# A change to a kernel

A Trainium2 kernel in Tile for eight cores. Each change is traced through the code before it is run; then its result is given, and at the end why.

## The inputs

From the reference program:

~~~python
kernel_name = 'mk_pixart_resid_d1_seqx_r4_3f8715'
~~~

The reference program's inputs, by name, type and shape, before any split over the cores:

~~~text
x: bfloat16 [16, 128, 256]
ctx_1024: bfloat16 [16, 128, 256]
condB_tau: bfloat16 [16]
fside_BxS2_0: bfloat16 [16, 128]
L0_xcond_Wq: bfloat16 [256, 256]
L0_xcond_bq: bfloat16 [256]
L0_xcond_Wk: bfloat16 [256, 256]
L0_xcond_bk: bfloat16 [256]
L0_xcond_Wv: bfloat16 [256, 256]
L0_xcond_bv: bfloat16 [256]
L0_xcond_Wo: bfloat16 [256, 256]
L0_xcond_bo: bfloat16 [256]
L0_ffn_W1: bfloat16 [8, 256, 1024]
L0_ffn_b1: bfloat16 [8, 1024]
L0_ffn_W2: bfloat16 [8, 1024, 256]
L0_ffn_b2: bfloat16 [8, 256]
L0_ffn_Wr: bfloat16 [256, 8]
L0_ffn_br: bfloat16 [8]
~~~

## The kernel

This version passes the check below.

~~~python
import concourse.bass as bass
from concourse import mybir
from concourse.libnrt import PhysicalAddress, get_dma_mask_from_physical, logical_to_physical_core_id
BF = mybir.dt.bfloat16
F32 = mybir.dt.float32
F16 = mybir.dt.float16
I32 = mybir.dt.int32
U32 = mybir.dt.uint32
AF = mybir.ActivationFunctionType
OP = mybir.AluOpType
AX = mybir.AxisListType
ET = mybir.EngineType
def input_shard_spec():
    c = ("core_a", "core_b", "hbm")
    return {
        "x": (c, None, None),
        "ctx_1024": (c, None, None),
        "condB_tau": (c,),
        "fside_BxS2_0": (c, None),
    }
def kernel(tc, ins, outs):
    nc = tc.nc
    with (
        tc.sbuf_pool(name="const", bufs=1) as cp,
        tc.sbuf_pool(name="work", bufs=2) as wp,
        tc.tile_pool(name="ps", bufs=1, space=bass.MemoryType.PSUM) as pp,
        tc.manual_schedule(engines={ET.PE, ET.DVE, ET.Activation, ET.Pool, ET.SP}),
    ):
        body(tc, nc, ins, outs[0], cp, wp, pp)
def body(tc, nc, ins, out, cp, wp, pp):
    nbuf = {"A": 2, "B": 3, "C": 2, "D": 1}
    def psum(tag, shape, dt=F32):
        return pp.tile(shape, dt, name="ps" + tag, tag=tag, bufs=nbuf[tag])
    def sb(name, shape, dt=BF):
        return cp.tile(shape, dt, name=name)
    vcopy = nc.vector.tensor_copy
    acopy = nc.scalar.copy
    mm = nc.tensor.matmul
    def zero(eng, ap):
        eng.memset(ap.bitcast(U32), 0)
    x, ctx = sb("x", [128, 2, 256]), sb("ctx", [128, 2, 256])
    W = {n: sb("W" + n, [128, 2, 256]) for n in "qkvo"}
    def loadw(eng, n):
        eng.dma_start(out=W[n][:], in_=ins["L0_xcond_W" + n][:, :].rearrange("(t p) i -> p t i", p=128))
    ones = sb("ones", [128, 128])
    nc.gpsimd.memset(ones[:], 1.0)
    ident = sb("ident", [128, 128])
    nc.gpsimd.affine_select(out=ident[:], in_=ones[:], pattern=[[1, 128]], compare_op=OP.is_equal, fill=0.0, base=0, channel_multiplier=-1)
    warm = sb("warm", [128, 512])
    zero(nc.vector, warm[:])
    aug = sb("aug", [128, 2, 16, 32])
    augr = sb("augr", [128, 2, 2, 128])
    dl = sb("dl", [2, 2, 128])
    bop = sb("bop", [128, 256])
    zero(nc.gpsimd, aug[:])
    zero(nc.vector, dl[:])
    zero(nc.vector, bop[:])
    tau = sb("tau", [128, 2])
    bvb = sb("bvb", [128, 256])
    nc.sync.dma_start(out=x[:], in_=ins["x"][:, :, :].rearrange("b s d -> s b d"))
    nc.scalar.dma_start(out=ctx[:], in_=ins["ctx_1024"][:, :, :].rearrange("b s d -> s b d"))
    loadw(nc.sync, "k")
    nc.scalar.preload_act_table_set("natural_log_exp_and_others")
    loadw(nc.sync, "q")
    nc.sync.dma_start(out=tau[:], in_=ins["condB_tau"][:].unsqueeze(0).broadcast_to([128, 2]))
    nc.sync.dma_start(out=dl[1:2], in_=ins["fside_BxS2_0"][:, :].unsqueeze(0))
    nc.sync.dma_start(out=aug[0:1, 0, :, 0:16], in_=ins["L0_xcond_bq"][:].rearrange("(o h c) -> o h c", o=1, c=16))
    nc.sync.dma_start(out=aug[0:1, 1, :, 0:16], in_=ins["L0_xcond_bk"][:].rearrange("(o h c) -> o h c", o=1, c=16))
    loadw(nc.sync, "v")
    nc.sync.dma_start(out=bvb[:], in_=ins["L0_xcond_bv"][:].unsqueeze(0).broadcast_to([128, 256]))
    loadw(nc.sync, "o")
    nc.sync.dma_start(out=bop[0:1, :], in_=ins["L0_xcond_bo"][:].unsqueeze(0))
    wkT = sb("wkT", [128, 2, 16, 32])
    wqT = sb("wqT", [128, 2, 16, 32])
    zero(nc.vector, augr[:])
    nc.vector.memset(augr[0:2], 1.0)
    eps = sb("eps", [128, 1], F32)
    nc.vector.memset(eps[:], 1e-5)
    nc.gpsimd.memset(aug[0:2, :, :, 16:17], 1.0)
    nc.gpsimd.memset(aug[0:1, :, :, 16:17], 0.0)
    zero(nc.gpsimd, wkT[:])
    zero(nc.gpsimd, wqT[:])
    nc.gpsimd.tensor_scalar(augr[0:2, 1], dl[:], 0.25, None, OP.mult)
    nc.gpsimd.memset(augr[0:1, 1], 1.0)
    nc.gpsimd.tensor_scalar(augr[0:1, 0], tau[0:1, :].unsqueeze(2).broadcast_to([1, 2, 128]), 0.25, None, OP.mult)
    msp = sb("msp", [128, 8, 128])
    zero(nc.gpsimd, msp[:])
    nsel = sb("nsel", [128, 4, 128])
    nc.gpsimd.memset(nsel[:], -1.0)
    nc.gpsimd.affine_select(out=nsel[:], in_=nsel[:], pattern=[[1, 4], [0, 128]], compare_op=OP.is_equal, fill=0.0, base=0, channel_multiplier=-1)
    va = sb("va", [128, 2, 16, 17])
    for b in range(2):
        nc.gpsimd.memset(va[:, b, :, 16:17], 1.0)
    wr = sb("wr", [128, 2, 8])
    nc.gpsimd.dma_start(out=wr[:], in_=ins["L0_ffn_Wr"][:, :].rearrange("(t p) e -> p t e", p=128))
    brb = sb("brb", [128, 8])
    nc.gpsimd.dma_start(out=brb[:], in_=ins["L0_ffn_br"][:].unsqueeze(0).broadcast_to([128, 8]))
    b1r = sb("b1r", [128, 128])
    zero(nc.gpsimd, b1r[64:128])
    nc.gpsimd.dma_start(out=b1r[0:64], in_=ins["L0_ffn_b1"][:, :].rearrange("e (j p) -> (e j) p", p=128))
    b2 = sb("b2", [8, 256])
    nc.gpsimd.dma_start(out=b2[:], in_=ins["L0_ffn_b2"][:, :])
    land = [sb(f"land{b}", [128, 7, 256]) for b in range(2)]
    w1, w2 = [], []
    for e in range(8):
        a = sb(f"w1_{e}", [128, 2, 1024])
        nc.sync.dma_start(out=a[:], in_=ins["L0_ffn_W1"][e].rearrange("(k p) n -> p k n", p=128))
        w1.append(a)
        b = sb(f"w2_{e}", [128, 8, 256])
        nc.sync.dma_start(out=b[:], in_=ins["L0_ffn_W2"][e].rearrange("(j p) d -> p j d", p=128))
        w2.append(b)
    def const_regs(eng, vals):
        r = {}
        for v in vals:
            r[v] = eng.alloc_register(f"c{v}")
            eng.reg_mov(r[v], v)
        return r
    cT = const_regs(nc.tensor, (1, 2, 256))
    cA = const_regs(nc.scalar, (1, 2, 256))
    cV = const_regs(nc.vector, (1, 2, 256))
    pw_ = psum("C", [128, 512])
    for i in range(6):
        mm(pw_[:], lhsT=warm[:, 0:128], rhs=warm[:], start=True, stop=True)
    mv1 = sb("mv1", [128, 2, 2], F32)
    lv1 = sb("lv1", [128, 2], F32)
    rs1 = sb("rs1", [128, 2], F32)
    rt1 = sb("rt1", [128, 2], F32)
    xs = sb("xs", [128, 2, 256])
    for b in range(2):
        st = wp.tile([128, 6], F32, name="st")
        nc.vector.bn_stats(st[:], x[:, b, :])
        nc.vector.bn_aggr(mv1[:, b, :], st[:])
    nc.scalar.activation(lv1[:], mv1[:, :, 1], AF.Ln, bias=eps[:])
    nc.scalar.activation(rs1[:], lv1[:], AF.Exp, scale=-0.5)
    ctxT, xsT = sb("ctxT", [128, 2, 256]), sb("xsT", [128, 2, 256])
    wvT, woT = sb("wvT", [128, 2, 256]), sb("woT", [128, 2, 256])
    def transp(src, tag):
        ps = psum(tag, [128, 2, 256], BF)
        for kt in range(2):
            for t in range(2):
                nc.tensor.transpose(ps[:, kt, t * 128 : (t + 1) * 128], src[:, t, kt * 128 : (kt + 1) * 128], ident[:])
        return ps
    def pad(dst, ps, cpy):
        for kt in range(2):
            cpy(out=dst[:, kt, :, 0:16], in_=ps[:, kt, :].rearrange("p (h c) -> p h c", c=16))
    p_ctx = transp(ctx, "A")
    p_wk = transp(W["k"], "B")
    p_wq = transp(W["q"], "B")
    vcopy(out=ctxT[:], in_=p_ctx[:])
    pad(wkT, p_wk, acopy)
    nc.vector.scalar_tensor_tensor(rt1[:], rs1[:], 0.25, tau[:], OP.mult, OP.mult)
    for b in range(2):
        nc.vector.tensor_scalar(xs[:, b, :], x[:, b, :], mv1[:, b, 0:1], rt1[:, b : b + 1], OP.subtract, OP.mult)
    pad(wqT, p_wq, acopy)
    qt, kt_ = sb("qt", [128, 4, 256]), sb("kt", [128, 4, 256])
    def proj(i, wT, src, dst, o2, tag, cpy):
        ps = psum(tag, [128, 2, 256])
        for o in range(2):
            sl = slice((o2 * 2 + o) * 4, (o2 * 2 + o) * 4 + 4)
            mm(ps[:, o, :], lhsT=aug[:, i, sl, :], rhs=augr[:, i], start=True, stop=False)
            for k in range(2):
                mm(ps[:, o, :], lhsT=wT[:, k, sl, :], rhs=src[:, k, :], start=False, stop=(k == 1))
        cpy(out=dst[:, o2 * 2 : o2 * 2 + 2, :], in_=ps[:])
    p_wv = transp(W["v"], "A")
    proj(1, wkT, ctxT, kt_, 0, "B", acopy)
    p_xs = transp(xs, "D")
    vcopy(out=xsT[:], in_=p_xs[:])
    proj(1, wkT, ctxT, kt_, 1, "B", vcopy)
    acopy(out=wvT[:], in_=p_wv[:])
    proj(0, wqT, xsT, qt, 0, "B", vcopy)
    proj(0, wqT, xsT, qt, 1, "B", acopy)
    for t in land:
        zero(nc.gpsimd, t[:])
    tri = sb("tri", [128, 128])
    nc.gpsimd.affine_select(out=tri[:], in_=ones[:], pattern=[[1, 128]], compare_op=OP.is_ge, fill=0.0, base=0, channel_multiplier=-1)
    iota8 = sb("iota8", [128, 8], F32)
    nc.gpsimd.iota(iota8[:], pattern=[[1, 8]], base=0, channel_multiplier=0, allow_small_or_imprecise_dtypes=True)
    iota256 = sb("iota256", [128, 256])
    nc.gpsimd.iota(iota256[:], pattern=[[1, 256]], base=1, channel_multiplier=0, allow_small_or_imprecise_dtypes=True)
    iota512 = sb("iota512", [128, 512], F16)
    nc.gpsimd.iota(iota512[:], pattern=[[1, 512]], base=1, channel_multiplier=0, allow_small_or_imprecise_dtypes=True)
    row0 = sb("row0", [128, 128])
    zero(nc.gpsimd, row0[:])
    nc.gpsimd.memset(row0[0:1], 1.0)
    o256 = sb("o256", [128, 128])
    nc.gpsimd.memset(o256[:], 1.0 / 256.0)
    groups = [(b, j) for b in range(2) for j in range(4)]
    S, T, PO, PT, MT = {}, {}, {}, {}, {}
    def score(g, tag, l, r, dct):
        b, j = groups[g]
        ps = psum(tag, [128, 4, 128])
        rows = slice(32 * j, 32 * j + 32)
        tb = slice(b * 128, b * 128 + 128)
        for o in range(4):
            mm(ps[:, o, :], lhsT=l[rows, o, tb], rhs=r[rows, o, tb], start=(o == 0), stop=(o == 3), skip_group_check=True)
        dct[g] = ps
    def scores(g):
        score(g, "B", qt, kt_, S)
    def scoresT(g):
        score(g, "A", kt_, qt, T)
    def rowmax(g):
        with nc.allow_low_precision(reason="row max in bf16"):
            nc.vector.tensor_reduce(out=msp[:, g, 0:4], in_=S[g][:], axis=AX.X, op=OP.max)
    def turnmax(g):
        ps = psum("D", [128, 128])
        mm(ps[:], lhsT=msp[:, g, :], rhs=ident[:], start=True, stop=True)
        mt = wp.tile([128, 128], BF, name="mt", bufs=2)
        acopy(out=mt[:], in_=ps[:])
        MT[g] = mt
    def submax(g):
        for o in range(4):
            mm(T[g][:, o, :], lhsT=nsel[:, o, :], rhs=MT[g][:], start=False, stop=True, skip_group_check=True)
        pt = wp.tile([128, 4, 128], BF, name="pt", bufs=3)
        nc.scalar.activation(pt[:], T[g][:], AF.Exp)
        PT[g] = pt
    def pv(g):
        b, j = groups[g]
        if j == 0:
            PO[b] = psum("C", [128, 16, 17])
        for o in range(4):
            h = o * 4 + j
            mm(PO[b][:, h, :], lhsT=PT[g][:, o, :], rhs=va[:, b, h, :], start=True, stop=True)
    x2 = sb("x2", [128, 2, 256], F32)
    x2T = sb("x2T", [128, 2, 2, 128], F32)
    mv2 = sb("mv2", [128, 2, 2], F32)
    lv2 = sb("lv2", [128, 2], F32)
    rs2 = sb("rs2", [128, 2], F32)
    xl = sb("xl", [128, 2, 256])
    lg = sb("lg", [128, 2, 8], F32)
    mx = sb("mx", [128, 2, 8], F32)
    ix = sb("ix", [128, 2, 8], U32)
    AT, PR, PX = {}, {}, {}
    ATT = {}
    def norm(b):
        po = PO[b]
        rec = wp.tile([128, 16], F32, name="rec")
        nc.vector.reciprocal(rec[:], po[:, :, 16])
        at = wp.tile([128, 256], BF, name="at")
        nc.vector.tensor_tensor(at[:].rearrange("p (h c) -> p h c", c=16), po[:, :, 0:16], rec[:].unsqueeze(2).broadcast_to([128, 16, 16]), OP.mult)
        pt_ = psum("D", [128, 2, 128], BF)
        for k in range(2):
            nc.tensor.transpose(pt_[:, k, :], at[:, k * 128 : k * 128 + 128], ident[:])
        AT[b] = pt_
    def outproj0(b):
        pr = psum("A", [128, 256])
        mm(pr[:], lhsT=row0[:], rhs=bop[:], start=True, stop=False)
        mm(pr[:], lhsT=ident[:], rhs=x[:, b, :], start=False, stop=False)
        PR[b] = pr
    def turn(b):
        atT = wp.tile([128, 2, 128], BF, name="atT")
        vcopy(out=atT[:], in_=AT[b][:])
        ATT[b] = atT
    def outproj(b):
        for k in range(2):
            mm(PR[b][:], lhsT=ATT[b][:, k, :], rhs=woT[:, k, :], start=False, stop=(k == 1))
    def wide(b):
        px = psum("B", [128, 2, 128])
        for d in range(2):
            ds_ = slice(d * 128, d * 128 + 128)
            mm(px[:, d, :], lhsT=bop[:, ds_], rhs=row0[:], start=True, stop=False)
            mm(px[:, d, :], lhsT=x[:, b, ds_], rhs=ident[:], start=False, stop=False)
            for k in range(2):
                mm(px[:, d, :], lhsT=woT[:, k, ds_], rhs=ATT[b][:, k, :], start=False, stop=(k == 1))
        acopy(out=x2T[:, b], in_=px[:])
    def stats2(b):
        st = wp.tile([128, 6], F32, name="st")
        nc.vector.bn_stats(st[:], PR[b][:])
        nc.vector.bn_aggr(mv2[:, b, :], st[:])
        nc.scalar.activation(lv2[:, b : b + 1], mv2[:, b, 1:2], AF.Ln, bias=eps[:])
        nc.scalar.activation(rs2[:, b : b + 1], lv2[:, b : b + 1], AF.Exp, scale=-0.5)
    def logits_mm(b):
        pl = psum("B", [128, 8])
        for k in range(2):
            mm(pl[:], lhsT=x2T[:, b, k, :], rhs=wrc[:, k, :], start=(k == 0), stop=(k == 1))
        return pl
    def logits(b, pl):
        nc.vector.scalar_tensor_tensor(lg[:, b, :], pl[:], rs2[:, b : b + 1], brb[:], OP.mult, OP.add)
        nc.vector.max(mx[:, b, :], lg[:, b, :])
        nc.vector.max_index(ix[:, b, :], mx[:, b, :], lg[:, b, :])
    def ln2(b):
        nc.vector.tensor_scalar(xl[:, b, :], PR[b][:], mv2[:, b, 0:1], rs2[:, b : b + 1], OP.subtract, OP.mult)
    for b in range(2):
        ps = psum("C", [128, 256])
        for k in range(2):
            mm(ps[:], lhsT=ctxT[:, k, b * 128 : b * 128 + 128], rhs=wvT[:, k, :], start=(k == 0), stop=(k == 1))
        nc.vector.tensor_tensor(va[:, b, :, 0:16], ps[:].rearrange("p (h c) -> p h c", c=16), bvb[:].rearrange("p (h c) -> p h c", c=16), OP.add)
    for g in range(3):
        scores(g)
    scoresT(0)
    rowmax(0)
    p_wo = transp(W["o"], "A")
    turnmax(0)
    pm = psum("D", [128, 2, 8])
    for k in range(2):
        mm(pm[:, 0, :], lhsT=o256[:], rhs=wr[:, k, :], start=(k == 0), stop=(k == 1))
    wrc = sb("wrc", [128, 2, 8], F32)
    nc.vector.tensor_tensor(wrc[:], wr[:], pm[:, 0:1, :].broadcast_to([128, 2, 8]), OP.subtract)
    pb = psum("C", [128, 2, 8], BF)
    for k in range(2):
        nc.tensor.transpose(pb[:, k, :], b2[:, k * 128 : k * 128 + 128], ident[0:8, 0:8])
    b2T = sb("b2T", [128, 2, 8], F32)
    acopy(out=b2T[:], in_=pb[:])
    rowmax(1)
    for g in range(8):
        if g + 2 < 8:
            rowmax(g + 2)
        if g + 1 < 8:
            turnmax(g + 1)
        submax(g)
        if g == 0:
            acopy(out=woT[:], in_=p_wo[:])
        if g == 7:
            norm(0)
        if g >= 1:
            pv(g - 1)
        if g + 1 < 8:
            scoresT(g + 1)
        if g + 3 < 8:
            scores(g + 3)
    pv(7)
    outproj0(0)
    turn(0)
    outproj(0)
    norm(1)
    stats2(0)
    wide(0)
    outproj0(1)
    turn(1)
    outproj(1)
    wide(1)
    pl0 = logits_mm(0)
    stats2(1)
    pl1 = logits_mm(1)
    logits(0, pl0)
    ln2(0)
    logits(1, pl1)
    for b in range(2):
        acopy(out=x2[:, b, :], in_=PR[b][:])
    pwarm = psum("C", [128, 512])
    for i in range(2):
        mm(pwarm[:], lhsT=warm[:, 0:128], rhs=warm[:], start=True, stop=True)
    hot = sb("hot", [128, 2, 2, 2, 8])
    hs = sb("hs", [128, 2, 2, 8])
    io_b = iota8[:].unsqueeze(1).unsqueeze(1).broadcast_to([128, 2, 2, 8])
    ix_b = ix[:, :, 0:2].unsqueeze(3).broadcast_to([128, 2, 2, 8])
    nc.vector.tensor_tensor(hot[:, :, :, 0, :], io_b, ix_b, OP.is_equal)
    nc.vector.tensor_tensor(hs[:, :, 0], hot[:, :, 0, 0], hot[:, :, 1, 0], OP.add)
    ln2(1)
    nc.vector.tensor_tensor(hot[:, :, :, 1, :], io_b, ix_b, OP.is_gt)
    dd = sb("dd", [128, 2], F32)
    nc.vector.tensor_tensor(dd[:], mx[:, :, 1], mx[:, :, 0], OP.subtract)
    ex = sb("ex", [128, 2], F32)
    nc.scalar.activation(ex[:], dd[:], AF.Exp)
    junk = sb("junk", [128, 1], F32)
    nc.scalar.activation(junk[:], eps[:], AF.Gelu_apprx_tanh)
    pc = psum("B", [128, 4, 8])
    mm(pc[:, 2, :], lhsT=ones[:], rhs=hs[:, 0, 0], start=True, stop=False)
    mm(pc[:, 2, :], lhsT=ones[:], rhs=hs[:, 1, 0], start=False, stop=True)
    mm(pc[:, 0, :], lhsT=tri[:], rhs=hs[:, 0, 0], start=True, stop=True)
    mm(pc[:, 1, :], lhsT=tri[:], rhs=hs[:, 1, 0], start=True, stop=False)
    mm(pc[:, 1, :], lhsT=ones[:], rhs=hs[:, 0, 0], start=False, stop=True)
    ci = sb("ci", [1, 16], I32)
    nc.vector.tensor_scalar(ci[:, 0:8], pc[0:1, 2, :], 1.0, None, OP.max)
    posm = sb("posm", [128, 2, 8], F32)
    nc.vector.tensor_tensor(posm[:], pc[:, 0:2, :], hs[:, :, 0, :], OP.mult)
    why = "counts and prefix sums of 256 tokens' two experts each"
    def load(engs, lo, hi, mn, mxv):
        _, v = nc.values_load_multi_w_load_instructions(
            ci[0:1, lo:hi], engines=engs, min_val=mn, max_val=mxv, skip_runtime_bounds_check_because=why)
        return v
    for i in range(3):
        mm(pwarm[:], lhsT=warm[:, 0:128], rhs=warm[:], start=True, stop=True)
    cnt = load([ET.PE, ET.Activation], 0, 8, 1, 256)
    t1 = [nc.tensor.shape_register(3 * e) for e in range(8)]
    tb_ = [nc.tensor.shape_register(3 * e + 1) for e in range(8)]
    t2 = [nc.tensor.shape_register(3 * e + 2) for e in range(8)]
    a2 = [nc.scalar.shape_register(e) for e in range(8)]
    v1 = [nc.vector.shape_register(2 * e) for e in range(8)]
    v2 = [nc.vector.shape_register(2 * e + 1) for e in range(8)]
    def s1(c, n):
        return [(c[1], n), (c[1], c[1]), (c[1], c[1]), (c[1], c[1])]
    def s2(c, n):
        return [(c[1], n), (c[256], c[2]), (c[1], c[1]), (c[1], c[1])]
    def sbc(c, n):
        return [(0, n), (c[1], c[2]), (c[1], c[1]), (c[1], c[1])]
    pgm = sb("pgm", [128, 8, 2, 256])
    def onehot(e, engs):
        for b, eng in enumerate(engs):
            eng.tensor_scalar(pgm[:, e, b, :], iota256[:], posm[:, b, e : e + 1], None, OP.is_equal)
    yb = [sb(f"yb{i}", [128, 2, 256]) for i in range(2)]
    for t in yb:
        zero(nc.gpsimd, t[:])
    ys = sb("ys", [128, 2, 768])
    XG, H = {}, {}
    def gather(e):
        nc.tensor.move_shape([t1[e], tb_[e], t2[e]], [s1(cT, cnt[e]), sbc(cT, cnt[e]), s2(cT, cnt[e])])
        px = psum("A", [128, 2, 256])
        for k in range(2):
            for b in range(2):
                mm(px[:, k, :].shape_from_register(t1[e]), lhsT=xl[:, b, k * 128 : k * 128 + 128],
                   rhs=pgm[:, e, b, :].shape_from_register(t1[e]), start=(b == 0), stop=(b == 1))
        nc.vector.move_shape([v1[e], v2[e]], [s1(cV, cntV[e]), s2(cV, cntV[e])])
        xg = wp.tile([128, 2, 256], BF, name="xg", bufs=3)
        vcopy(out=xg[:].shape_from_register(v2[e]), in_=px[:].shape_from_register(v2[e]))
        XG[e] = xg
    def mlp1(e):
        nc.scalar.move_shape([a2[e]], [s2(cA, cnt[e])])
        h = wp.tile([128, 8, 256], BF, name="h")
        xg = XG[e]
        for j2 in range(4):
            ps = psum("BBBD"[j2], [128, 2, 256])
            c = e * 8 + j2 * 2
            mm(ps[:].shape_from_register(t2[e]), lhsT=b1r[:],
               rhs=ident[:, c : c + 2].unsqueeze(2).broadcast_to([128, 2, 256]).shape_from_register(tb_[e]),
               start=True, stop=False, skip_group_check=True)
            for jj in range(2):
                j = j2 * 2 + jj
                for k in range(2):
                    mm(ps[:, jj, :].shape_from_register(t1[e]), lhsT=w1[e][:, k, j * 128 : j * 128 + 128],
                       rhs=xg[:, k, :].shape_from_register(t1[e]), start=False, stop=(k == 1), skip_group_check=True)
            nc.scalar.activation(h[:, j2 * 2 : j2 * 2 + 2, :].shape_from_register(a2[e]), ps[:].shape_from_register(a2[e]), AF.Gelu_apprx_tanh)
        H[e] = h
    def mlp2(e):
        py = psum("C", [128, 2, 256])
        h = H[e]
        for dt in range(2):
            for j in range(8):
                mm(py[:, dt, :].shape_from_register(t1[e]), lhsT=w2[e][:, j, dt * 128 : dt * 128 + 128],
                   rhs=h[:, j, :].shape_from_register(t1[e]), start=(j == 0), stop=(j == 7))
        for dt in range(2):
            nc.vector.tensor_scalar(yb[e % 2][:, dt, :].shape_from_register(v1[e]), py[:, dt, :].shape_from_register(v1[e]), b2T[:, dt, e : e + 1], None, OP.add)
        vcopy(out=ys[:, :, bass.ds(off[e], 256)], in_=yb[e % 2][:])
    wts = sb("wts", [128, 2, 2], F32)
    pw = sb("pw", [128, 2, 512])
    sw = sb("sw", [128, 4, 2, 128])
    def weights():
        cpos = sb("cpos", [128, 2, 8], F32)
        nc.vector.tensor_tensor(cpos[:], pc[:, 0:2, 0:8], offs[:].unsqueeze(1).broadcast_to([128, 2, 8]), OP.add)
        sp4 = sb("sp4", [128, 2, 2, 8], F32)
        nc.vector.tensor_tensor(sp4[:], hot[:, :, :, 0, :], cpos[:].unsqueeze(2).broadcast_to([128, 2, 2, 8]), OP.mult)
        sp = sb("sp", [128, 2, 2], F32)
        nc.vector.tensor_reduce(out=sp[:], in_=sp4[:], axis=AX.X, op=OP.add)
        nc.vector.tensor_scalar(dd[:], ex[:], 1.0, None, OP.add)
        nc.vector.reciprocal(wts[:, :, 0], dd[:])
        nc.vector.tensor_tensor(wts[:, :, 1], ex[:], wts[:, :, 0], OP.mult)
        return sp
    def weighted(b, sp):
        pa_ = wp.tile([128, 512], BF, name="pwa")
        pb_ = wp.tile([128, 512], BF, name="pwb")
        nc.vector.tensor_scalar(pa_[:], iota512[:], sp[:, b, 0:1], wts[:, b, 0:1], OP.is_equal, OP.mult)
        nc.vector.tensor_scalar(pb_[:], iota512[:], sp[:, b, 1:2], wts[:, b, 1:2], OP.is_equal, OP.mult)
        nc.vector.tensor_tensor(pw[:, b, :], pa_[:], pb_[:], OP.add)
    def turn_weights(c2):
        pt2 = psum("A", [128, 2, 2, 128], BF)
        for c in range(2):
            for b in range(2):
                i = c2 * 2 + c
                nc.tensor.transpose(pt2[:, c, b, :], pw[:, b, i * 128 : i * 128 + 128], ident[:])
        vcopy(out=sw[:, c2 * 2 : c2 * 2 + 2], in_=pt2[:])
    VV, VP = (nc.vector, nc.vector), (nc.vector, nc.gpsimd)
    onehot(0, VV)
    onehot(1, VV)
    cntV = load([ET.DVE], 0, 8, 1, 256)
    gather(0)
    nc.vector.tensor_tensor(hs[:, :, 1], hot[:, :, 0, 1], hot[:, :, 1, 1], OP.add)
    for b in range(2):
        mm(pc[:, 3, :], lhsT=ones[:], rhs=hs[:, b, 1], start=(b == 0), stop=(b == 1))
    gather(1)
    vcopy(out=ci[:, 8:16], in_=pc[0:1, 3, :])
    offs = sb("offs", [128, 8], F32)
    vcopy(out=offs[:], in_=pc[:, 3, :])
    sp = weights()
    off = load([ET.DVE], 8, 16, 0, 512)
    onehot(2, VP)
    mlp1(0)
    for e in range(1, 8):
        if e < 7:
            gather(e + 1)
        if e < 6:
            onehot(e + 2, VP)
        mlp1(e)
        if e in (2, 3):
            weighted(e - 2, sp)
        if e in (5, 6):
            turn_weights(e - 5)
        mlp2(e - 1)
    mlp2(7)
    yr = sb("yr", [128, 4, 256])
    for c2 in range(2):
        pt2 = psum("AB"[c2], [128, 2, 2, 128], BF)
        for c in range(2):
            for dt in range(2):
                i = c2 * 2 + c
                nc.tensor.transpose(pt2[:, c, dt, :], ys[:, dt, i * 128 : i * 128 + 128], ident[:])
        (vcopy if c2 else acopy)(out=yr[:, c2 * 2 : c2 * 2 + 2], in_=pt2[:].rearrange("p c t f -> p c (t f)"))
    ob = [sb(f"ob{b}", [128, 256]) for b in range(2)]
    for b in range(2):
        po = psum("C", [128, 256])
        for c in range(4):
            mm(po[:], lhsT=sw[:, c, b, :], rhs=yr[:, c, :], start=(c == 0), stop=(c == 3))
        nc.vector.tensor_tensor(ob[b][:], po[:], x2[:, b, :], OP.add)
    with tc.collective(replica_groups=[list(range(8))], shared_outs=[t[:] for t in land], sems=2) as cc:
        for arm in tc.SwitchCoreId([ET.Pool]):
            rank = arm.logical % 8
            phys = [logical_to_physical_core_id(arm.logical - rank + r, arm.node_id_4, trn_type="TRN2") for r in range(8)]
            if rank == 0:
                cc.wait_entry_barrier(synchronizes=[t[:] for t in land])
                total = sum(bin(get_dma_mask_from_physical(phys[r], phys[0])).count("1") for r in range(1, 8))
                for b in range(2):
                    cc.wait_inc(cc.sems[b], total, acquire=[land[b][:]])
            else:
                pa = PhysicalAddress.from_phys(phys[0], node_id=arm.node_id_4)
                mask = get_dma_mask_from_physical(phys[rank], phys[0])
                for b in range(2):
                    cc.remote_dma(land[b][:, rank - 1, :], ob[b][:], remote_sem=cc.sems[b], pid=pa.pnc, routing_id=pa.rid, dma_engine_mask=mask)
    od = out[:, :, :].rearrange("(r b) s d -> b s r d", b=2)
    for b in range(2):
        nc.sync.dma_start(out=od[b, :, 0, :], in_=ob[b][:])
    for b in range(2):
        nc.sync.dma_start(out=od[b, :, 1:8, :], in_=land[b][:])
~~~

## The check

Each version is built for the chip and then run in the instruction-level simulator with its race detector on. The run must end, and the outputs must be finite and agree with the reference within bounds. A version can fail by a data race, a semaphore race, a deadlock, NaN or inf, wrong values, a read of memory that it has not written, or a refusal by the build. The simulator fills memory that was never written with NaN and refuses most reads of bytes that still belong to an earlier tile. Tile gives a tile its slot at its first write; tiles of one tag take their slots in the order in which the code first writes them, while other ready work may be reordered; a deadlock over slots is found when the kernel is built.

## Change 1, to the kernel above

~~~diff
--- before.py
+++ after.py
@@ -28,7 +28,7 @@
     ):
         body(tc, nc, ins, outs[0], cp, wp, pp)
 def body(tc, nc, ins, out, cp, wp, pp):
-    nbuf = {"A": 2, "B": 3, "C": 2, "D": 1}
+    nbuf = {"A": 3, "B": 3, "C": 2}
     def psum(tag, shape, dt=F32):
         return pp.tile(shape, dt, name="ps" + tag, tag=tag, bufs=nbuf[tag])
     def sb(name, shape, dt=BF):
@@ -52,8 +52,10 @@
     augr = sb("augr", [128, 2, 2, 128])
     dl = sb("dl", [2, 2, 128])
     bop = sb("bop", [128, 256])
-    zero(nc.gpsimd, aug[:])
-    zero(nc.vector, dl[:])
+    nc.vector.memset(dl[:], 4.0)
+    zero(nc.vector, aug[:])
+    nc.vector.memset(aug[0:2, :, :, 16:17], 1.0)
+    nc.vector.memset(aug[0:1, :, :, 16:17], 0.0)
     zero(nc.vector, bop[:])
     tau = sb("tau", [128, 2])
     bvb = sb("bvb", [128, 256])
@@ -64,8 +66,8 @@
     loadw(nc.sync, "q")
     nc.sync.dma_start(out=tau[:], in_=ins["condB_tau"][:].unsqueeze(0).broadcast_to([128, 2]))
     nc.sync.dma_start(out=dl[1:2], in_=ins["fside_BxS2_0"][:, :].unsqueeze(0))
+    nc.sync.dma_start(out=aug[0:1, 1, :, 0:16], in_=ins["L0_xcond_bk"][:].rearrange("(o h c) -> o h c", o=1, c=16))
     nc.sync.dma_start(out=aug[0:1, 0, :, 0:16], in_=ins["L0_xcond_bq"][:].rearrange("(o h c) -> o h c", o=1, c=16))
-    nc.sync.dma_start(out=aug[0:1, 1, :, 0:16], in_=ins["L0_xcond_bk"][:].rearrange("(o h c) -> o h c", o=1, c=16))
     loadw(nc.sync, "v")
     nc.sync.dma_start(out=bvb[:], in_=ins["L0_xcond_bv"][:].unsqueeze(0).broadcast_to([128, 256]))
     loadw(nc.sync, "o")
@@ -76,30 +78,30 @@
     nc.vector.memset(augr[0:2], 1.0)
     eps = sb("eps", [128, 1], F32)
     nc.vector.memset(eps[:], 1e-5)
-    nc.gpsimd.memset(aug[0:2, :, :, 16:17], 1.0)
-    nc.gpsimd.memset(aug[0:1, :, :, 16:17], 0.0)
-    zero(nc.gpsimd, wkT[:])
-    zero(nc.gpsimd, wqT[:])
-    nc.gpsimd.tensor_scalar(augr[0:2, 1], dl[:], 0.25, None, OP.mult)
-    nc.gpsimd.memset(augr[0:1, 1], 1.0)
-    nc.gpsimd.tensor_scalar(augr[0:1, 0], tau[0:1, :].unsqueeze(2).broadcast_to([1, 2, 128]), 0.25, None, OP.mult)
-    msp = sb("msp", [128, 8, 128])
-    zero(nc.gpsimd, msp[:])
-    nsel = sb("nsel", [128, 4, 128])
-    nc.gpsimd.memset(nsel[:], -1.0)
-    nc.gpsimd.affine_select(out=nsel[:], in_=nsel[:], pattern=[[1, 4], [0, 128]], compare_op=OP.is_equal, fill=0.0, base=0, channel_multiplier=-1)
-    va = sb("va", [128, 2, 16, 17])
-    for b in range(2):
-        nc.gpsimd.memset(va[:, b, :, 16:17], 1.0)
+    o256 = sb("o256", [128, 128])
+    nc.vector.memset(o256[:], 1.0 / 256.0)
     wr = sb("wr", [128, 2, 8])
     nc.gpsimd.dma_start(out=wr[:], in_=ins["L0_ffn_Wr"][:, :].rearrange("(t p) e -> p t e", p=128))
     brb = sb("brb", [128, 8])
     nc.gpsimd.dma_start(out=brb[:], in_=ins["L0_ffn_br"][:].unsqueeze(0).broadcast_to([128, 8]))
     b1r = sb("b1r", [128, 128])
-    zero(nc.gpsimd, b1r[64:128])
+    zero(nc.gpsimd, wkT[:])
+    zero(nc.gpsimd, wqT[:])
     nc.gpsimd.dma_start(out=b1r[0:64], in_=ins["L0_ffn_b1"][:, :].rearrange("e (j p) -> (e j) p", p=128))
     b2 = sb("b2", [8, 256])
     nc.gpsimd.dma_start(out=b2[:], in_=ins["L0_ffn_b2"][:, :])
+    zero(nc.gpsimd, b1r[64:128])
+    msp = sb("msp", [128, 8, 128])
+    zero(nc.gpsimd, msp[:])
+    va = sb("va", [128, 2, 16, 17])
+    for b in range(2):
+        nc.gpsimd.memset(va[:, b, :, 16:17], 1.0)
+    nones = sb("nones", [128, 4, 128])
+    nc.gpsimd.memset(nones[:], -1.0)
+    nsel = sb("nsel", [128, 4, 128])
+    for j in range(4):
+        r = slice(32 * j, 32 * j + 32)
+        nc.gpsimd.affine_select(out=nsel[r], in_=nones[r], pattern=[[1, 4], [0, 128]], compare_op=OP.is_equal, fill=0.0, base=0, channel_multiplier=-1)
     land = [sb(f"land{b}", [128, 7, 256]) for b in range(2)]
     w1, w2 = [], []
     for e in range(8):
@@ -147,11 +149,13 @@
     p_wk = transp(W["k"], "B")
     p_wq = transp(W["q"], "B")
     vcopy(out=ctxT[:], in_=p_ctx[:])
+    nc.scalar.activation(augr[0:2, 1], dl[:], AF.Copy, scale=0.25)
     pad(wkT, p_wk, acopy)
     nc.vector.scalar_tensor_tensor(rt1[:], rs1[:], 0.25, tau[:], OP.mult, OP.mult)
     for b in range(2):
         nc.vector.tensor_scalar(xs[:, b, :], x[:, b, :], mv1[:, b, 0:1], rt1[:, b : b + 1], OP.subtract, OP.mult)
     pad(wqT, p_wq, acopy)
+    nc.scalar.activation(augr[0:1, 0], tau[0:1, :].unsqueeze(2).broadcast_to([1, 2, 128]), AF.Copy, scale=0.25)
     qt, kt_ = sb("qt", [128, 4, 256]), sb("kt", [128, 4, 256])
     def proj(i, wT, src, dst, o2, tag, cpy):
         ps = psum(tag, [128, 2, 256])
@@ -163,14 +167,14 @@
         cpy(out=dst[:, o2 * 2 : o2 * 2 + 2, :], in_=ps[:])
     p_wv = transp(W["v"], "A")
     proj(1, wkT, ctxT, kt_, 0, "B", acopy)
-    p_xs = transp(xs, "D")
+    p_xs = transp(xs, "A")
     vcopy(out=xsT[:], in_=p_xs[:])
     proj(1, wkT, ctxT, kt_, 1, "B", vcopy)
-    acopy(out=wvT[:], in_=p_wv[:])
+    vcopy(out=wvT[:], in_=p_wv[:])
     proj(0, wqT, xsT, qt, 0, "B", vcopy)
     proj(0, wqT, xsT, qt, 1, "B", acopy)
-    for t in land:
-        zero(nc.gpsimd, t[:])
+    p_wo = transp(W["o"], "A")
+    acopy(out=woT[:], in_=p_wo[:])
     tri = sb("tri", [128, 128])
     nc.gpsimd.affine_select(out=tri[:], in_=ones[:], pattern=[[1, 128]], compare_op=OP.is_ge, fill=0.0, base=0, channel_multiplier=-1)
     iota8 = sb("iota8", [128, 8], F32)
@@ -182,44 +186,59 @@
     row0 = sb("row0", [128, 128])
     zero(nc.gpsimd, row0[:])
     nc.gpsimd.memset(row0[0:1], 1.0)
-    o256 = sb("o256", [128, 128])
-    nc.gpsimd.memset(o256[:], 1.0 / 256.0)
+    for t in land:
+        zero(nc.gpsimd, t[:])
     groups = [(b, j) for b in range(2) for j in range(4)]
     S, T, PO, PT, MT = {}, {}, {}, {}, {}
-    def score(g, tag, l, r, dct):
+    def scores(dsts):
+        tiles = []
+        for g, tag in dsts:
+            ps = psum(tag, [128, 4, 128])
+            (T if tag == "A" else S)[g] = ps
+            tiles.append(ps)
+        for o in range(4):
+            for (g, tag), ps in zip(dsts, tiles):
+                b, j = groups[g]
+                l, r = (kt_, qt) if tag == "A" else (qt, kt_)
+                rows = slice(32 * j, 32 * j + 32)
+                tb = slice(b * 128, b * 128 + 128)
+                mm(ps[:, o, :], lhsT=l[rows, o, tb], rhs=r[rows, o, tb], start=(o == 0), stop=(o == 3), skip_group_check=True)
+    def rowmax(g):
+        j = groups[g][1]
+        with nc.allow_low_precision(reason="row max in bf16"):
+            nc.vector.tensor_reduce(out=msp[:, g, 32 * j : 32 * j + 4], in_=S[g][:], axis=AX.X, op=OP.max)
+    def turnmax(g):
         b, j = groups[g]
-        ps = psum(tag, [128, 4, 128])
-        rows = slice(32 * j, 32 * j + 32)
-        tb = slice(b * 128, b * 128 + 128)
+        ps = PO[1 - b][:, 272:400]
+        r = slice(32 * j, 32 * j + 32)
+        mm(ps, lhsT=msp[:, g, :], rhs=ident[:], start=True, stop=True)
+        mt = wp.tile([128, 128], BF, name="mt", bufs=2)
+        acopy(out=mt[r, :], in_=ps[r, :])
+        MT[g] = mt
+    def submax(g, more):
+        tiles = []
+        for g2, tag in more:
+            ps = psum(tag, [128, 4, 128])
+            (T if tag == "A" else S)[g2] = ps
+            tiles.append(ps)
+        j = groups[g][1]
+        r = slice(32 * j, 32 * j + 32)
         for o in range(4):
-            mm(ps[:, o, :], lhsT=l[rows, o, tb], rhs=r[rows, o, tb], start=(o == 0), stop=(o == 3), skip_group_check=True)
-        dct[g] = ps
-    def scores(g):
-        score(g, "B", qt, kt_, S)
-    def scoresT(g):
-        score(g, "A", kt_, qt, T)
-    def rowmax(g):
-        with nc.allow_low_precision(reason="row max in bf16"):
-            nc.vector.tensor_reduce(out=msp[:, g, 0:4], in_=S[g][:], axis=AX.X, op=OP.max)
-    def turnmax(g):
-        ps = psum("D", [128, 128])
-        mm(ps[:], lhsT=msp[:, g, :], rhs=ident[:], start=True, stop=True)
-        mt = wp.tile([128, 128], BF, name="mt", bufs=2)
-        acopy(out=mt[:], in_=ps[:])
-        MT[g] = mt
-    def submax(g):
-        for o in range(4):
-            mm(T[g][:, o, :], lhsT=nsel[:, o, :], rhs=MT[g][:], start=False, stop=True, skip_group_check=True)
+            mm(T[g][:, o, :], lhsT=nsel[r, o, :], rhs=MT[g][r, :], start=False, stop=True, skip_group_check=True)
+            for (g2, tag), ps in zip(more, tiles):
+                b2_, j2 = groups[g2]
+                l, rr = (kt_, qt) if tag == "A" else (qt, kt_)
+                rows = slice(32 * j2, 32 * j2 + 32)
+                tb = slice(b2_ * 128, b2_ * 128 + 128)
+                mm(ps[:, o, :], lhsT=l[rows, o, tb], rhs=rr[rows, o, tb], start=(o == 0), stop=(o == 3), skip_group_check=True)
         pt = wp.tile([128, 4, 128], BF, name="pt", bufs=3)
         nc.scalar.activation(pt[:], T[g][:], AF.Exp)
         PT[g] = pt
     def pv(g):
         b, j = groups[g]
-        if j == 0:
-            PO[b] = psum("C", [128, 16, 17])
         for o in range(4):
             h = o * 4 + j
-            mm(PO[b][:, h, :], lhsT=PT[g][:, o, :], rhs=va[:, b, h, :], start=True, stop=True)
+            mm(PO[b][:, h * 17 : h * 17 + 17], lhsT=PT[g][:, o, :], rhs=va[:, b, h, :], start=True, stop=True)
     x2 = sb("x2", [128, 2, 256], F32)
     x2T = sb("x2T", [128, 2, 2, 128], F32)
     mv2 = sb("mv2", [128, 2, 2], F32)
@@ -232,12 +251,12 @@
     AT, PR, PX = {}, {}, {}
     ATT = {}
     def norm(b):
-        po = PO[b]
+        po = PO[b][:, 0:272].rearrange("p (h c) -> p h c", c=17)
         rec = wp.tile([128, 16], F32, name="rec")
         nc.vector.reciprocal(rec[:], po[:, :, 16])
         at = wp.tile([128, 256], BF, name="at")
         nc.vector.tensor_tensor(at[:].rearrange("p (h c) -> p h c", c=16), po[:, :, 0:16], rec[:].unsqueeze(2).broadcast_to([128, 16, 16]), OP.mult)
-        pt_ = psum("D", [128, 2, 128], BF)
+        pt_ = psum("B", [128, 2, 128], BF)
         for k in range(2):
             nc.tensor.transpose(pt_[:, k, :], at[:, k * 128 : k * 128 + 128], ident[:])
         AT[b] = pt_
@@ -284,39 +303,38 @@
         for k in range(2):
             mm(ps[:], lhsT=ctxT[:, k, b * 128 : b * 128 + 128], rhs=wvT[:, k, :], start=(k == 0), stop=(k == 1))
         nc.vector.tensor_tensor(va[:, b, :, 0:16], ps[:].rearrange("p (h c) -> p h c", c=16), bvb[:].rearrange("p (h c) -> p h c", c=16), OP.add)
-    for g in range(3):
-        scores(g)
-    scoresT(0)
-    rowmax(0)
-    p_wo = transp(W["o"], "A")
-    turnmax(0)
-    pm = psum("D", [128, 2, 8])
+    pm = psum("A", [128, 2, 8])
     for k in range(2):
         mm(pm[:, 0, :], lhsT=o256[:], rhs=wr[:, k, :], start=(k == 0), stop=(k == 1))
     wrc = sb("wrc", [128, 2, 8], F32)
     nc.vector.tensor_tensor(wrc[:], wr[:], pm[:, 0:1, :].broadcast_to([128, 2, 8]), OP.subtract)
-    pb = psum("C", [128, 2, 8], BF)
+    pb = psum("A", [128, 2, 8], BF)
     for k in range(2):
         nc.tensor.transpose(pb[:, k, :], b2[:, k * 128 : k * 128 + 128], ident[0:8, 0:8])
     b2T = sb("b2T", [128, 2, 8], F32)
     acopy(out=b2T[:], in_=pb[:])
+    for b in range(2):
+        PO[b] = psum("C", [128, 512])
+    scores([(0, "B"), (1, "B"), (2, "B")])
+    scores([(0, "A"), (1, "A")])
+    rowmax(0)
+    turnmax(0)
     rowmax(1)
     for g in range(8):
         if g + 2 < 8:
             rowmax(g + 2)
         if g + 1 < 8:
             turnmax(g + 1)
-        submax(g)
-        if g == 0:
-            acopy(out=woT[:], in_=p_wo[:])
+        more = []
+        if g + 2 < 8:
+            more.append((g + 2, "A"))
+        if g + 3 < 8:
+            more.append((g + 3, "B"))
+        submax(g, more)
         if g == 7:
             norm(0)
         if g >= 1:
             pv(g - 1)
-        if g + 1 < 8:
-            scoresT(g + 1)
-        if g + 3 < 8:
-            scores(g + 3)
     pv(7)
     outproj0(0)
     turn(0)
@@ -408,7 +426,7 @@
         h = wp.tile([128, 8, 256], BF, name="h")
         xg = XG[e]
         for j2 in range(4):
-            ps = psum("BBBD"[j2], [128, 2, 256])
+            ps = psum("BBBA"[j2], [128, 2, 256])
             c = e * 8 + j2 * 2
             mm(ps[:].shape_from_register(t2[e]), lhsT=b1r[:],
                rhs=ident[:, c : c + 2].unsqueeze(2).broadcast_to([128, 2, 256]).shape_from_register(tb_[e]),
~~~

### Trace

1. Diff in order.
- `nbuf`: PSUM tags become A 3, B 3, C 2, no D.
- `dl` is filled with 4.0; the `aug` zeroing and its column 16 memsets move to the Vector queue.
- The bk DMA precedes the bq DMA.
- The Pool writes of `augr` go away; `o256` moves up to Vector; the Pool order changes; `nones` is new (1 KiB per partition); `nsel` is built per 32-row block.
- Two ScalarE `AF.Copy` activations write `augr`.
- `p_xs` takes tag A; `wvT` is copied by Vector; `p_wo` and `woT` move up.
- The `land` zeroing moves later.
- `scores`, `rowmax`, `turnmax`, `submax` and `pv` are rewritten; scratch lives in `PO[1 - b][:, 272:400]`.
- `norm` uses a slice of `PO` and a tag B tile; `pm` and `pb` take tag A; `PO` is created early.
- The main loop passes `more`; `mlp1` uses "BBBA".

2. Banks and leftover names. 3+3+2 = 8 banks of 2 KiB, the whole PSUM. The old users of D were `p_xs`, `turnmax`, `pm`, `pt_` and "BBBD"; each is changed, so `nbuf[tag]` finds every key. `score` and `scoresT` have no remaining callers. `submax` names its local `b2_`, so `b2` is untouched.

3. Does `augr` hold the same values? Before: [0,0]=tau/4, [1,0]=1, [0,1]=1, [1,1]=dl/4. Now `memset(augr[0:2], 1.0)` sets both rows; `activation(augr[0:2, 1], dl[:], AF.Copy, scale=0.25)` gives row 0 as 4.0·0.25 = 1 and row 1 as dl/4, because the DMA fills `dl[1:2]` after the memset. Shapes are [2,2,128] on both sides. The tau activation writes `augr[0:1, 0]` from a [1,2,128] broadcast. Program order puts the first before `proj(1, ...)` and the second before `proj(0, ...)`, so Tile sees both as read-after-write. ScalarE computes func(scale·in+bias) in fp32; 0.25 is exact. Copy is among the filler functions of every table set, as the Trainium skill's ScalarE activation page states.

4. `aug`: the zero, then `aug[0:2, ..., 16:17]` = 1, then row 0 back to 0, then the bias DMAs into columns 0:16 of row 0. Rows and columns end as before. Does the bias DMA wait for the memset? Both touch `aug`, and Tile tracks write-after-write; the Vector memset waits on no DMA, so the SP queue is not trapped.

5. Pool moves. `b1r[0:64]` is loaded before `b1r[64:128]` is zeroed; the partitions are disjoint, and both precede `mlp1`. `o256` is written before `pm`. `row0`, `tri` and the iotas still precede their readers. `land` is zeroed before the collective.

6. Row maxima, j=0, 1, 3. `rowmax` writes `msp[:, g, 32j:32j+4]`; other columns are zero. `turnmax` multiplies by `ident`, so `ps[32j+o, q]` is the maximum for o at query q. `acopy` moves rows r only, so `mt` is unwritten elsewhere. Is an unwritten row read? `rhs=MT[g][r, :]` reads only r, with `nsel[r, o, :]` at the same start partition 0, 32 or 96. Rows 32j+4 onward are zeros times zeros, finite.

7. `nsel[r]` per block: keep -1 where o minus the channel is 0. Is the channel counted from the slice's start? The Trainium skill does not say. If it is, rows 32j+o hold -1 as needed. If it were absolute, j>0 would get zeros, and the maximum would simply not be subtracted; `norm` divides by the summed column 16, so the shift cancels unless exp overflows. The kind of input and the block-local intent make wrong values unlikely in either case.

8. Written bits in T. `scores` uses start at o=0, which clears the bank; o=1..3 overwrite clear bits; `submax` then adds with start=False to all four blocks. The matmuls interleaved with them go to other tiles, hence other banks. For g=0: T0 rows 0:32, T2 rows 64:96, S3 rows 96:128. Does one bank get two row tiles at once? T[g]'s score and its `submax` both use row tile j; between two TensorE writes, the Trainium skill's PSUM page allows concurrency trouble only for different row tiles in one bank. Slot reuse T0→T3 goes through the exp of T0, so it is synchronised.

9. Scratch in `PO`. g=0..3 use `PO[1]`, g=4..7 use `PO[0]`, columns 272:400; `pv` writes h·17..h·17+17, at most 272. At g=3, `turnmax(4)` writes `PO[0]`, ScalarE reads it, then `pv(2)` writes the same bank. Is the read kept apart from that write? Both lie in one tile, and Tile serialises same-bank pairs of two engines within a tensor. start=True clears the bank's bits but not data; every `pv` is a single start/stop matmul, so nothing is lost. `norm(0)` at g=7 comes after `turnmax(7)` (g=6) and `pv(3)` (g=4). All matmuls in `PO` use 128 rows.

10. Slots, tag C (2): `pw_`, two va tiles, then PO[1] by `turnmax(0)`, PO[0] by `pv(0)`. The va tiles are released by Vector adds. `pwarm` takes PO[0]'s slot after `norm(0)`. No wait points forward.

11. Tag A (3): p_ctx, p_wv, p_xs, p_wo (p_ctx's slot), pm, pb, T0, T1, T2. p_wv is released by the Vector copy after the kt_ copy, whose matmuls need only xsT-independent inputs and earlier PE work. T3, first written inside `submax(1)`, waits for exp(0), which ScalarE issues before anything depending on T3. T4 waits for exp(1), and T7 (g=5) for exp(4). Then PR0, PR1 and gather(0)'s px fill three; gather(1) reuses what `ln2` and the x2 copies freed, all earlier in program order. The fourth `mlp1` tile, too, takes a slot freed earlier in program order.

12. Tag B (3): S0, S1, S2; S3 in `submax(0)` needs rowmax(0), already issued; S7 (g=4) needs rowmax(4), issued at g=2. AT0 at g=7 needs S released, the last by rowmax(7) at g=5. Next AT1, px0, px1, pl0, pl1, pc: px1 comes after `turn(0)` and `turn(1)`. `pc` lives until `weights()`, which precedes `mlp1(0)`.

13. `mt` has 2 slots: mt(g) and mt(g+1) are live at `submax(g)`; mt(g+2) is written after it. `pt` has 3. `woT` is now written before its readers `outproj` and `wide`. The `wvT` copy precedes the va matmuls.

14. Weighing. No certain fault turned up. The riskiest access is the scratch sharing `PO[1 - b]` with live heads, closed by `PO[1 - b][:, 272:400]` being outside `PO[b][:, h * 17 : h * 17 + 17]` and by the same-bank tracking within that tile. The remaining doubt is the builder's treatment of `affine_select` on partial blocks, which softmax mostly tolerates. The forecast is a pass.

Verdict before the run: it passes the check (chance of passing: 83 in 100).

### Result

The version passed the check.

## Why change 1 passed

A near version read memory that it had not written, or went out of bounds:

~~~text
concourse.bass_interp.WorkerFailure: Worker process crashed during simulation: 6 (exit code 1)
Worker 6 raised RuntimeError: Attempt to read data for sbuf tensor land0_170 (id: 32) accessed memory that's uninitialized
~~~

From that version to this one:

~~~diff
--- before.py
+++ after.py
@@ -55,4 +55,7 @@
     nc.vector.memset(dl[:], 4.0)
     zero(nc.vector, aug[:])
+    nc.vector.memset(aug[0:2, :, :, 16:17], 1.0)
+    nc.vector.memset(aug[0:1, :, :, 16:17], 0.0)
+    zero(nc.vector, bop[:])
     tau = sb("tau", [128, 2])
     bvb = sb("bvb", [128, 256])
@@ -74,9 +77,8 @@
     zero(nc.vector, augr[:])
     nc.vector.memset(augr[0:2], 1.0)
-    zero(nc.vector, bop[:])
     eps = sb("eps", [128, 1], F32)
     nc.vector.memset(eps[:], 1e-5)
-    nc.vector.memset(aug[0:2, :, :, 16:17], 1.0)
-    nc.vector.memset(aug[0:1, :, :, 16:17], 0.0)
+    o256 = sb("o256", [128, 128])
+    nc.vector.memset(o256[:], 1.0 / 256.0)
     wr = sb("wr", [128, 2, 8])
     nc.gpsimd.dma_start(out=wr[:], in_=ins["L0_ffn_Wr"][:, :].rearrange("(t p) e -> p t e", p=128))
@@ -185,6 +187,6 @@
     zero(nc.gpsimd, row0[:])
     nc.gpsimd.memset(row0[0:1], 1.0)
-    o256 = sb("o256", [128, 128])
-    nc.gpsimd.memset(o256[:], 1.0 / 256.0)
+    for t in land:
+        zero(nc.gpsimd, t[:])
     groups = [(b, j) for b in range(2) for j in range(4)]
     S, T, PO, PT, MT = {}, {}, {}, {}, {}
~~~

The place that could most easily have broken is the fill of `land`. Change 1 removes `for t in land:` / `zero(nc.gpsimd, t[:])` from its old place after the projections and writes it again after `nc.gpsimd.memset(row0[0:1], 1.0)`. The re-added pair keeps the version right.

The near version lacks exactly that pair: among the differing lines, only these name `land`. Its run stopped on worker 6 with a read of `land0_170` that "accessed memory that's uninitialized".

The code shows why. Only the `rank == 0` arm announces a count with `acquire=[land[b][:]]` and receives the peers' rows. In the other arms `ob[b]` is sent into core 0's `land`, and nothing fills the sender's own copy. Yet every core runs `nc.sync.dma_start(out=od[b, :, 1:8, :], in_=land[b][:])`. On a core of non-zero rank the Pool memset is therefore the only local writer of those bytes. The rule that the simulator refuses such a read comes from the stated check and from the message.

The other new risk, the maxima in `PO[1 - b][:, 272:400]`, stays clear of the heads: h = 15 ends at column 15·17 + 17 = 272. The `o256` change only moves a fill to the Vector queue and further ahead of its reader. The `bop` move matters for values: in the near version `zero(nc.vector, bop[:])` comes after the DMA into `bop[0:1, :]` and overwrites the bias, but that cannot cause a read of uninitialized memory in `land`.

On a chip. No chip run of this version is shown, and a pass in the simulator leaves that open.

The trace in hindsight. The forecast was right. Step 5 decided it with "`land` is zeroed before the collective", but it did not name the store on non-zero ranks that reads `land`, and step 14 ranked the `PO` scratch as riskiest instead.

Step 10 holds on the order of first writes: `turnmax(0)` writes PO[1] first, and `pv(0)`, at g=1, writes PO[0] before `turnmax(4)` does at g=3. After `pw_` and two va tiles, PO[1] is fourth and PO[0] fifth. `norm(0)` and `norm(1)` both come before `pwarm`, so whichever of the two slots it takes, no wait points forward.

Step 7 left the channel's origin in `affine_select` open and argued both cases; the pass shows only that the outputs agree.

To carry over. When a fill is moved in a multi-core kernel, check each rank's own readers: a buffer that peers fill on one core only still needs a local writer on every other core that stores it.
